# A change to a kernel

A Trainium2 kernel in raw Bass. Each change is traced through the code before it is run; then its result is given, and at the end why.

## The inputs

From the reference program:

~~~python
kernel_name = 'mk_xattn_ffn_d2_seqx_r8_ec6e37'
~~~

The reference program's inputs, by name, type and shape:

~~~text
x: float32 [4, 512, 128]
ctx_1024: float32 [4, 154, 128]
mask_BxS2_if0: int32 [4, 154]
L0_xattn_Wk: float32 [128, 128]
L0_xattn_bk: float32 [128]
L0_xattn_Wv: float32 [128, 128]
L0_xattn_bv: float32 [128]
L0_xattn_Wq: float32 [128, 128]
L0_xattn_bq: float32 [128]
L0_xattn_Woff: float32 [80, 128]
L0_xattn_boff: float32 [80]
L0_xattn_Wo: float32 [128, 128]
L0_xattn_bo: float32 [128]
L0_ffn_gate_w: float32 [32, 128]
L0_ffn_w1: float32 [32, 128, 96]
L0_ffn_w3: float32 [32, 128, 96]
L0_ffn_w2: float32 [32, 96, 128]
L0_ffn_e_bias: float32 [32]
L1_xattn_Wq: float32 [16, 128, 8]
L1_xattn_bq: float32 [16, 8]
L1_xattn_Wk: float32 [16, 128, 8]
L1_xattn_bk: float32 [16, 8]
L1_xattn_Wv: float32 [16, 128, 8]
L1_xattn_bv: float32 [16, 8]
L1_xattn_gamma: float32 [128]
L1_xattn_beta: float32 [128]
L1_ffn_gate_W: float32 [8, 128]
L1_ffn_W_gate: float32 [8, 512, 128]
L1_ffn_W_up: float32 [8, 512, 128]
L1_ffn_W_down: float32 [8, 128, 512]
~~~

## The kernel

This version passes the check below. Parts that the changes do not touch are left out, as marked.

~~~python
import math
from collections import namedtuple
from contextlib import ExitStack
import concourse.bass as bass
from concourse import mybir
F32 = mybir.dt.float32
F32R = mybir.dt.float32r
BF16 = mybir.dt.bfloat16
I32 = mybir.dt.int32
U32 = mybir.dt.uint32
ALU = mybir.AluOpType
ACT = mybir.ActivationFunctionType
AX_X = mybir.AxisListType.X
P = 128
B, S, D = 4, 512, 128
M = 154
H, HD = 16, 8
NK = 5
QT = S // P
GH = 4
NG = H // GH
# ... lines 22 to 30 left out
TOKENS = B * S
# ... lines 32 to 66 left out
XPAIRS, YPAIRS = 6, 3
KV_BANKS = (7, 6)
VALUE_BANKS = (5, 4)
GU_BANKS, ROWS_BANK = (1, 5), 3
TABLE_BANKS = (2, 4)
TABLE_PIECES = 6
TABLE_STEP = 63
EARLY_KEYS_STEP = ALL_STEPS + 2
KEYS_PAIR, VALUES_PAIR, TABLE_PAIR, BANDS_PAIR, SHARES_PAIR, ROWS_PAIR = 0, 1, 1, 9, 17, 20
TAIL_PAIRS = (18, 20, 22, 24)
FILLS_PAIR = 6
SCATTERS_EARLY = 8
GATHERS_PAIR, SUMS_PAIR = 35, 42
XB0, YB0 = 12, 6
SHIFTED = (0, 1, 7, 13, 19)
SCALED = [it for it in range(1, SINK - 1) if it + 1 not in SHIFTED]
K1 = 2
CHUNKS = F1D // P
TILES = K1 * TOKENS // P + E1 - 1
PAD_ROW = K1 * TOKENS
SCALED_RESULTS = tuple((b, (1,)) for b in range(B))
LANES_MADE = 4
GATHERED = [16 * K0 * B // 2] * QT + [0] * 2
XBUFS, YBUFS = 6, 3
PERIOD = 3 * NG
FRONT_FIRST, BACK_LAST = -11, 25
MAX_FIRST = -5
GATHER_FIRST, ADD_FIRST = -22, -14
Q_SLOTS = {-7: 0, -5: 1, -4: 2, -2: 3}
MAX_UNITS = []
for _g in range(NG):
    MAX_UNITS += [("max", _g, 0), ("max", _g, 1)]
    if _g >= 1:
        MAX_UNITS.append(("turn", _g - 1, 0))
# ... lines 101 to 106 stand in the diff
SIDE = {}
for _r in range(FRONT_FIRST, PERIOD * (B - 1) + BACK_LAST + 1):
    for _b in range(B):
        _q = _r - PERIOD * _b
        if _q in (3, 6, 9, 12):
            SIDE["ott", _b, _q // 3 - 1] = len(SIDE)
    for _b in range(B):
        _q = _r - PERIOD * _b
        if _q == -8:
            SIDE["xn2T", _b, 0] = len(SIDE)
        if _q in Q_SLOTS:
            SIDE["q", _b, Q_SLOTS[_q]] = len(SIDE)
        if _q == 23:
            SIDE["xn3T", _b, 0] = len(SIDE)
        if _q == 25:
            SIDE["cost", _b, 0] = len(SIDE)
SPLIT_SLOTS = [25 + n for n in range(10)] + [38 + n for n in range(5)]
EXPERT_LOADS = 8
LOAD_STEPS = [8 + 4 * n for n in range(EXPERT_LOADS)]
N_CONSTS, N_LATE = 16, 19
INDEX_STEP = 17
TABLE_IN_RANGE = "the tile table is made on the chip: row sums of tile counts bounded by the shapes, and an expert held to the last one"
Norm = namedtuple("Norm", "st mv log rstd shift")
_OUTS = [((B, S, D), "float32")]
class Steps:
    def __init__(self, eng, sem):
        self.eng, self.sem, self.n = eng, sem, 0
    def tick(self, ins):
        self.n += 1
        return ins.then_inc(self.sem, 1)
    def settle(self):
        if self.n:
            self.eng.wait_ge(self.sem, self.n)
    def link(self, ins):
        self.tick(ins)
        self.settle()
def seq_kernel(nc, a, out):
    ctx = ExitStack()
    with ctx:
# ... lines 146 to 149 left out
        PS = ctx.enter_context(nc.psum_tensor("PS", [P, 8, 512], F32))
        index = nc.dram_tensor("index", [2, HK, S], BF16).ap()
# ... lines 152 to 156 left out
        pcol = sb("pcol", [P, 10 + GH])
        jmask = sb("jmask", [P, GH])
        jmaskb = sb("jmaskb", [P, GH], BF16)
        locrow = sb("locrow", [HK, S])
# ... lines 161 to 176 left out
        bqk1 = sb("bqk1", [P, 2, NG])
        bmask = sb("bmask", [P, 2, NG])
# ... lines 179 to 213 left out
        xnT = ssb("xnT", [D, S])
        qT = ssb("qT", [D, S])
        dxf = ssb("dxf", [HK, S])
        ibf = ssb("ibf", [HK, S], BF16)
        v0 = ssb("v0", [HK, S])
        v1 = xn0[0:HK].rearrange("p t d -> p (t d)")
        vi = ssb("vi", [HK, S], I32)
# ... lines 221 to 223 left out
        oh = ssb("oh", [P, SLOTS_OH, GH + 1, S], BF16)
        gs = ssb("gs", [P, 2, S])
        mski = gs[0:HK].rearrange("p a s -> p (a s)")[:, 0:B * M].bitcast(I32).rearrange("p (b m) -> p b m", b=B)
        qhg = ssb("qhg", [P, 2, NG, QT, GH * HD])
        dxg = ssb("dxg", [P, 2, NG, NK, QT * GH])
        pk = ssb("pk", [P, NK, 2, QT * GH, HD])
        vv = ssb("vv", [P, 3, QT * GH, HD, NK, 2])
        first_tabs = [vv[:, i].rearrange("p q c k s -> p (q c k s)")[:, 0:S] for i in range(2)]
# ... lines 232 to 237 left out
        ctxT = ssb("ctxT", [D, S])
# ... lines 239 to 253 left out
        Kb2 = ksb("Kb2", [P, B, NG, P], F32R)
        V2d = ksb("V2d", [P, B, NG, P])
        V1 = ksb("V1", [P, B, NG * P])
        NMp = ksb("NMp", [P, 2, QT, P])
        ctailp = ksb("ctailp", [D, B, P])
        p_ctx = ExitStack()
        psb = lambda name, shape, dt=F32: sb(name, shape, dt, p_ctx)
        x0 = psb("x0", [P, XB0, D])
        xT0 = psb("xT0", [D, 2, 2 * P])
        s0 = psb("s0", [I0, 2, 2 * P])
        h0 = psb("h0", [I0, 2, 2 * P])
        y0 = psb("y0", [P, YB0, D])
        tabi1 = psb("tabi1", [1, 2, PART_TILES], I32)
        tsel = psb("tsel", [P, NT * K0 // PARTS, E0])
        apart = psb("apart", [P, 2968])
        tabi0 = psb("tabi0", [1, 2, PART_TILES], I32)
        apart1 = psb("apart1", [P, 80])
        ktmp = psb("ktmp", [P, 2 * B, NG // 2, M])
        khi = psb("khi", [P, 2 * B, NG // 2, M], F32R)
        tn = psb("tn", [P, 4, E0])
        tni = psb("tni", [P, E0], I32)
        tpast = psb("tpast", [P, 2, E0])
        ttab = psb("ttab", [P, 4])
        tsum = psb("tsum", [P, 2, 16 + E0])
        yskip = psb("yskip", [P, PARTS, E0])
        apart2 = psb("apart2", [P, 52])
        wgu0 = psb("wgu0", [D, 2, 2, 2 * I0])
        tabi = (tabi0, tabi1)
        w0 = psb("w0", [D, E0 * 2 * I0])
        wd0 = psb("wd0", [I0, E0 * D])
        p_ctx.close()
        a_ctx = kv_ctx
        asb = lambda name, shape, dt=F32: sb(name, shape, dt, a_ctx)
        qf = asb("qf", [P, 2, NG, S], F32R)
# ... lines 288 to 297 stand in the diff
        pnT = asb("pnT", [D, S])
        xn3T = asb("xn3T", [D, S])
        xn3 = xn1
        with ExitStack() as raw_ctx:
            wg1r = sb("wg1r", [D, E1 * F1D], F32, raw_ctx)
            wu1r = sb("wu1r", [D, E1 * F1D], F32, raw_ctx)
        wg1l = asb("wg1l", [D, E1 * F1D], F32R)
        wu1l = asb("wu1l", [D, E1 * F1D], F32R)
        a_ctx.close()
        top_ctx.close()
        f_ctx = ExitStack()
        fsb = lambda name, shape, dt=F32: sb(name, shape, dt, f_ctx)
        wg1h = fsb("wg1h", [D, E1 * F1D], F32R)
        wu1h = fsb("wu1h", [D, E1 * F1D], F32R)
        wd1 = fsb("wd1", [P, E1 * F1D])
        sR = fsb("sR", [P, NT, E1])
        sE = fsb("sE", [P, NT, E1])
        sG = fsb("sG", [P, NT, E1])
        sQ = fsb("sQ", [P, NT, E1])
        sT = fsb("sT", [P, NT, E1])
        srow = fsb("srow", [P, 4, NT])
        scol = fsb("scol", [P, 6, E1])
        smx = fsb("smx", [E1, 1])
        onesm = fsb("onesm", [P, P])
        keepm = fsb("keepm", [P, NT, E1])
        wdesc = fsb("wdesc", [P, E1])
        rbest = fsb("rbest", [P, 2, NT])
        pick = fsb("pick", [P, K1, NT, E1])
        pickb = fsb("pickb", [P, NT + 1, E1], BF16)
        tcnt = fsb("tcnt", [P, 2, E1])
        tcnti = fsb("tcnti", [P, E1], I32)
        tlow = fsb("tlow", [P, E1, E1])
        tend = fsb("tend", [P, E1])
        pose = fsb("pose", [P, K1, NT, E1])
        posi = fsb("posi", [P, 3, K1 * NT], I32)
        posf = fsb("posf", [P, 2, K1 * NT])
        tiles_of = fsb("tiles_of", [P, K1 * NT, 3, TILES], BF16)
        lane_of = fsb("lane_of", [P, K1 * NT, P], BF16)
        owner = fsb("owner", [1, TILES, E1])
        ownerf = fsb("ownerf", [1, 2, TILES])
        owneri = fsb("owneri", [1, TILES], I32)
        tabv = fsb("tabv", [P, 3, TILES])
        rowi = fsb("rowi", [P, TILES], I32)
        spare = fsb("spare", [P, TILES])
        tok = fsb("tok", [P, TILES], I32)
        dst = fsb("dst", [P, TILES], I32)
        xg = fsb("xg", [P, XBUFS, D])
        xgh = fsb("xgh", [D, 2, P], F32R)
        xgl = fsb("xgl", [D, 2, P], F32R)
        sg1 = fsb("sg1", [P, 2, F1D])
        h1 = fsb("h1", [P, 2, F1D])
        hT1 = fsb("hT1", [P, 2, F1D])
        yo = fsb("yo", [P, YBUFS, D])
        zb = fsb("zb", [P, B, K1, QT, D])
        f_ctx.close()
        names = """consts_in late_in experts0_in consts_made
            var0 rs0 shifts_ready xn0_ready bias_added tails prep_ps prep_read index_ready index_out tab_f tab_split tab_ready
            t2_ready oh_in0 oh_in1 oh_in2 oh_in3 oh_in4 oh_tail oh_main g_ps g_ev pt_ps pt_used vv_used sc_in sc_exp
            pkr_ready sc_raw peak_ready share_ready coef_ready vw_ready comb_done post_ps post_read var1 rs1 xn1_ready scored mask_ready rows_made
# ... lines 357 to 363 stand in the diff
            z_scaled z_in0 z_in1 z_in2 z_in3
            xg_ps xgh_ready xgl_ready gate_ps upp_ps sg1_ready h1_ready hT1_ps hT1_ready y1_ps yo_ready
            sk_row_in sk_row_exp sk_row_ln sk_part_max sk_col_max sk_col_spread sk_col_in sk_col_exp
            sk_part_sum sk_col_sum sk_col_ln sk_col_inv sk_ones""".split()
        assert len(names) == len(set(names))
        s = {n: sem(n) for n in names}
        block = ctx.enter_context(nc.Block())
        INV_SQRT = 1.0 / math.sqrt(HD)
        def prep_use(b, use):
            return len(PREP_USES) * b + PREP_USES.index(use)
        def prep_turn(b, use):
            return prep_use(b, use) if b else FIRST_TURNS.index(use)
        def prep_bank(b, use):
            return PS[:, 4 if b else FIRST_BANKS[use], :]
        def table_slots(b, first, second):
            return ((first if b else "tab1", "tab1", 1), (second if b else "tab0", "tab0", 0))
        def post_use(b, use):
            return len(POST_USES) * b + POST_USES.index(use)
        def steps():
            for g in range(ALL_STEPS + STEPS + POST_LAST + 1 - STEPS):
                yield g
        def parts(g):
            b, n = divmod(g, STEPS)
            preps = [(b + 1, n)] if b + 1 < B and n < PREP_SLOTS else []
            posts = [(b - d, part) for d in (2, 1) if 0 <= b - d < B - 1 for part in POST_SLOTS.get(n + STEPS * (d - 1), ())]
            return preps, posts
        @block.sync
        def _(sp):
            sp.dma_start(XR[:, 0:QT], a["x"][0:1].rearrange("a (t p) d -> p (a t) d", p=P)).then_inc(s["consts_in"], 16)
            consts = [(ident[:], a["ident"]), (wq0[:], a["wq0"]), (bq0[:], a["bq0"]), (bcol[:], a["bcol"]), (cx[:], a["cx"]),
                      (mski[:], a["mask"]),
                      (woff[:], a["woff"]), (pcol[:], a["pcol"]), (jmask[:], a["jmask"]), (locrow[:], a["locrow"]),
                      (wkv[:], a["wkv"]), (bkv[:], a["bkv"]), (vrow[:], a["vrow"]), (vtail[:], a["vtail"]),
                      (bkvp[:], a["bkvp"])]
            assert len(consts) + 1 == N_CONSTS
            for dst_, src in consts:
                sp.dma_start(dst_, src).then_inc(s["consts_in"], 16)
            late = [(XR[:, QT:], a["x"][1:].rearrange("a (t p) d -> p (a t) d", p=P)), (irow[:], a["irow"]), (upper[:], a["upper"]), (bo[:], a["bo"]), (wo[:], a["wo"]), (gw0[:], a["gw0"]),
                    (eb0[:], a["eb0"]), (ebase[:], a["ebase"]), (efill[:], a["ebase"]), (vtailp[:], a["vtailp"]), (lower[:], a["lower"]),
                    (wq1[:], a["wq1"]), (wk1[:], a["wk1"]), (wv1[:], a["wv1"]),
                    (bqk1[:], a["bqk1"]), (bv1[:], a["bv1"]), (gamma[:], a["gamma"]), (beta[:], a["beta"]), (gw1[:], a["gw1"])]
            assert len(late) == N_LATE
            for dst_, src in late:
                sp.dma_start(dst_, src).then_inc(s["late_in"], 16)
            sp.wait_ge(s["consts_made"], 2)
# ... lines 409 to 428 left out
            def spread(g):
# ... lines 430 to 436 left out
                sp.dma_start(oh[:, g % SLOTS_OH, 0:GH, :], rows.unsqueeze(0).to_broadcast([P, GH, S])).then_inc(landed, 16)
                sp.dma_start(oh[:, g % SLOTS_OH, GH, :], rows.unsqueeze(0).to_broadcast([P // GH, GH, S])).then_inc(landed, 16)
# ... lines 439 to 476 left out
            def store_rows(b):
# ... lines 478 to 480 left out
                sp.dma_start(xrows[b * S:(b + 1) * S].rearrange("(t p) d -> p t d", p=P), xn3[:, b % 2]).then_inc(s["xrows_out"], 16)
# ... lines 482 to 487 left out
            sp.wait_ge(s["ot_ps"], B * NG)
            sp.wait_ge(s["ot_ev"], B * NG)
# ... lines 490 to 502 left out
        def _(pool):
            pool.memset(nil[:], 0.0).then_inc(s["consts_made"], 1)
            pool.memset(T2[:], 0.0).then_inc(s["consts_made"], 1)
            pool.memset(rmask[:, QT, :], 0.0).then_inc(s["consts_made"], 1)
            pool.wait_ge(s["consts_in"], 16 * N_CONSTS)
            pool.tensor_copy(jmaskb[:], jmask[:]).then_inc(s["consts_made"], 1)
            c = Steps(pool, s["pool_step"])
            def prep(b, n):
                if n == 0:
                    for i in range(2):
                        if b:
                            pool.wait_ge(s["prep_ps"], prep_use(b - 1, "tab1") + 1)
                        src = cx[:, b, P + i:P + i + 32].unsqueeze(2).to_broadcast([D, 32, GH])
                        pool.tensor_copy(ctail[:, i, :].rearrange("p (r j) -> p r j", j=GH), src).then_inc(s["tails"], 1)
                if n == 3:
                    if b == 0:
                        pool.wait_ge(s["late_in"], 16 * N_LATE)
                        pool.tensor_copy(irowb[:], irow[:]).then_inc(s["consts_made"], 1)
                        pool.tensor_copy(upperb[:], upper[:]).then_inc(s["consts_made"], 1)
                        pool.memset(onesb[:], 1.0).then_inc(s["consts_made"], 1)
                        for i in range(2):
                            pool.tensor_scalar(bmask[:, i], bqk1[:, i], pcol[:, 3 + i:4 + i], None, ALU.mult).then_inc(s["consts_made"], 1)
# ... lines 525 to 557 left out
            def weigh_values(q, half, g):
# ... lines 559 to 562 left out
                w = coef[:, q % 2, mine].rearrange("p q k s -> p q (k s)").unsqueeze(2).to_broadcast([P, QT * GH // 2, HD, NK * 2])
# ... lines 564 to 594 left out
            for z in (V2d[:], NMp[:]):
# ... lines 596 to 651 left out
            def split_expert(n):
# ... lines 653 to 656 left out
                if n % 5 == 0:
                    pool.wait_ge(s["ot_ps"], NG * (n // 5 + 1))
# ... lines 659 to 668 left out
            def unit_reached(r):
                u, part = divmod(r, 3)
                pool.wait_ge(s[("s_b", "s_a", "ot_ps")[part]], u + 1)
# ... lines 672 to 705 left out
        def _(act):
            logs = Steps(act, s["act_step"])
            def deviation(nrm, x, n, ts=slice(0, QT)):
                act.wait_ge(s["var" + x], n)
                logs.link(act.activation(nrm.log[:, ts], nrm.mv[:, ts, 1], ACT.Ln, bias=pcol[:, 8 + GH:9 + GH]))
                act.activation(nrm.rstd[:, ts], nrm.log[:, ts], ACT.Exp, scale=-0.5).then_inc(s["rs" + x], 1)
            def norm_apply(nrm, src, to, b, use):
                act.wait_ge(s["shifts_ready"], SHIFT_USES.index((use, b)) + 1)
                for t in range(QT):
                    last = act.activation(to[:, t, :], src[:, t, :], ACT.Identity, bias=nrm.shift[:, t:t + 1], scale=nrm.rstd[:, t:t + 1])
                return last
            def prep(b, n):
# ... lines 718 to 726 left out
                if n == 4:
                    act.wait_ge(s["prep_ps"], prep_turn(b, "qT") + 1)
                    act.activation(qT[:], prep_bank(b, "qT"), ACT.Identity, bias=bcol[:, 0:1]).then_inc(s["prep_read"], 1)
                if n == 6:
                    act.wait_ge(s["prep_ps"], prep_turn(b, "off") + 1)
                    act.activation(v0[:], prep_bank(b, "off")[0:HK], ACT.Identity, bias=bcol[0:HK, 1:2]).then_inc(s["prep_read"], 1)
            def keys(i):
                act.wait_ge(s["k_ps"], i + 1)
                for j in range(2):
                    g = 2 * (i % 2) + j
                    src, bias = PS[:, KV_BANKS[i % 2], j * 256:j * 256 + M], bqk1[:, 1, g:g + 1]
                    act.activation(ktmp[:, i, j, :], src, ACT.Identity, bias=bias)
                    last = act.activation(khi[:, i, j, :], src, ACT.Identity, bias=bias)
                last.then_inc(s["k_ev"], 1)
            def spread_band(n):
# ... lines 742 to 744 left out
                act.mul(Kbd[:, b, gs_, j, 0:M], ktmp[:, i], pcol[:, 8 + j:9 + j]).then_inc(s["kbd_ready"], 1)
# ... lines 746 to 755 left out
            def post(b, n):
# ... lines 757 to 768 left out
                if n == 16:
                    act.wait_ge(s["post_ps"], post_use(b, "lg") + 1)
                    act.activation(rsc[:], PS[:, 3, 0:QT * E0].rearrange("p (t e) -> p t e", t=QT), ACT.Exp, scale=-1.0)\
                       .then_inc(s["post_read"], 1)
                    act.wait_ge(s["post_read"], post_use(b, "lg") + 1)
                    logs.link(act.activation(rsc[:], rsc[:], ACT.Ln, bias=pcol[:, 6:7]))
                    act.activation(rsc[:], rsc[:], ACT.Exp, scale=-1.0).then_inc(s["scored"], 1)
            def last_post():
# ... lines 777 to 791 left out
                for h, ts in enumerate(HALVES):
                    act.wait_ge(s["post_ps"], first + 6 + h + 1)
                    lg = PS[:, LG_BANKS[h], ts.start * E0:ts.stop * E0].rearrange("p (t e) -> p t e", e=E0)
                    logs.link(act.activation(rsc[:, ts], lg, ACT.Exp, scale=-1.0))
                    logs.link(act.activation(rsc[:, ts], rsc[:, ts], ACT.Ln, bias=pcol[:, 6:7]))
                    act.activation(rsc[:, ts], rsc[:, ts], ACT.Exp, scale=-1.0).then_inc(s["scored"], 1)
# ... lines 798 to 800 left out
            def tail_one_hot(g):
# ... lines 802 to 804 left out
                logs.link(act.activation(tail, tail, ACT.Abs, bias=pcol[:, 1:2], scale=-1.0))
                act.activation(tail, tail, ACT.Relu, bias=pcol[:, 6:7], scale=-1.0).then_inc(s["oh_tail"], 1)
# ... lines 807 to 812 left out
            for g in steps():
# ... lines 814 to 826 left out
                if g > NK and g % NK == 3 and g < ALL_STEPS + NK:
                    q = g // NK - 1
                    act.wait_ge(s["sc_in"], q + 1)
                    act.activation(ee[:], sc[:], ACT.Exp, scale=0.5 * INV_SQRT).then_inc(s["sc_exp"], 1)
# ... lines 831 to 850 left out
                act.wait_ge(s["zeros_made"], 1)
                for j in range(GH):
                    w = slice(32 * j, 32 * j + 32)
                    last = act.copy(V2d[w, b, :, w], bank[w].rearrange("p (g j c) -> p g j c", g=NG, j=GH)[:, :, j, :])
                last.then_inc(s["v_ev"], 1)
            copy_pair(0)
            for m in range(PAIRS + 2):
                if m + 1 < PAIRS:
                    copy_pair(m + 1)
                if m < PAIRS:
                    act.wait_ge(s["gu_ps"], m + 1)
                    if m >= 2:
                        act.wait_ge(s["h0_ready"], m - 1)
                    act.activation(s0[:, m % 2], PS[0:I0, GU_BANKS[m % 2], 0:2 * P], ACT.Silu).then_inc(s["s0_ready"], 1)
                if m >= 2:
                    u = m - 2
                    act.wait_ge(s["y0_ready"], u + 1)
                    part, v = divmod(u, PART_PAIRS)
                    act.dma_start(ys[part][2 * v * P:(2 * v + 2) * P].rearrange("(i p) d -> p i d", i=2),
                                  y0[:, 2 * (u % YPAIRS):2 * (u % YPAIRS) + 2, :]).then_inc(s["tile_out%d" % (u % YPAIRS)], 16)
                if m == KEYS_PAIR:
                    keys(7)
                if m == VALUES_PAIR:
                    values(3)
                if m >= FILLS_PAIR and (m - FILLS_PAIR) % 2 == 0 and (m - FILLS_PAIR) // 2 < (E0 - SP_FILLS) // FILLS_AT_ONCE:
                    if m == FILLS_PAIR:
                        act.wait_ge(s["tables_made"], 3)
                    fill_ends((m - FILLS_PAIR) // 2)
                if 0 <= m - BANDS_PAIR < 4 * B:
                    spread_band(m - BANDS_PAIR)
                if m in TAIL_PAIRS:
                    tail_values(TAIL_PAIRS.index(m))
            act.preload_act_table_set("natural_log_exp_and_others")
# ... lines 884 to 902 stand in the diff
                    if u >= 1:
                        act.wait_ge(s["ot_ps"], u)
                    act.wait_ge(s["s_b"], u + 1)
                    act.activation(Ex[:, 2:4, :], PS[:, 0:2, :], ACT.Exp, scale=INV_SQRT).then_inc(s["e_b"], 1)
                    act.wait_ge(s["s_c"], u + 1)
                    act.activation(Ex2[:], PS[:, 5, :], ACT.Exp, scale=INV_SQRT).then_inc(s["e_c"], 1)
                if part == 1:
                    act.wait_ge(s["s_a"], u + 1)
                    act.activation(Ex[:, 0:2, :], PS[:, 0:2, :], ACT.Exp, scale=INV_SQRT).then_inc(s["e_a"], 1)
                if part == 2:
                    act.wait_ge(s["ot_ps"], u + 1)
                    if u >= 1:
                        act.wait_ge(s["side_ps"], SIDE["ott", (u - 1) // NG, (u - 1) % NG] + 1)
                    act.copy(ots[:], PS[:, 5, :]).then_inc(s["ot_ev"], 1)
            for r in range(FRONT_FIRST, PERIOD * (B - 1) + BACK_LAST + 1):
                for b in range(B):
                    q = r - PERIOD * b
                    if 0 <= q < PERIOD:
                        exponentials(b, q // 3, q % 3)
                for b in range(B):
                    q = r - PERIOD * b
                    if q == -10:
                        deviation(NA, "0", B + b + 1)
                    if q == -8:
                        act.wait_ge(s["side_ps"], SIDE["xn2T", b, 0] + 1)
                        act.copy(pnT[:], PS[:, 4, :]).then_inc(s["side_read"], 1)
                    if q in Q_SLOTS:
                        query(b, Q_SLOTS[q])
                    if q == 15:
                        deviation(NB, "1", B + 1 + b + 1)
                    if q == 21:
                        deviation(NC, "3", b + 1)
                    if q == 23:
                        act.wait_ge(s["side_ps"], SIDE["xn3T", b, 0] + 1)
                        act.copy(xn3T[:], PS[:, 4, :]).then_inc(s["side_read"], 1)
# ... lines 938 to 958 left out
            act.activation(tiles_of[:, :, 1, :], tiles_of[:, :, 0, :], ACT.Identity, scale=pcol[:, 0:1]).then_inc(s["tiles_made"], 1)
# ... lines 960 to 990 left out
        def _(dve):
            dve.wait_ge(s["consts_in"], 16 * N_CONSTS)
            dve.wait_ge(s["consts_made"], 4)
            def norm_stats(c, nrm, src, var, done=0):
                for t in range(done, QT):
                    last = dve.bn_stats(nrm.st[:, t, :], src[:, t, :])
# ... lines 997 to 1000 left out
            def norm_apply(nrm, src, to, x, n):
                dve.wait_ge(s["rs" + x], n)
                for t in range(QT):
                    last = dve.tensor_scalar(to[:, t, :], src[:, t, :], nrm.mv[:, t, 0:1], nrm.rstd[:, t:t + 1], ALU.subtract, ALU.mult)
# ... lines 1005 to 1010 left out
            def prep(b, n):
# ... lines 1012 to 1017 left out
                if b == 0 and n == 5:
                    for i in range(B):
                        c.link(dve.tensor_copy(mskf[:], mski[:, i]))
                        c.link(dve.reduce_sum(len3[:, i, 0:1], mskf[:], AX_X))
# ... lines 1022 to 1026 left out
                if n == 9:
                    dve.wait_ge(s["prep_ps"], prep_turn(b, "qhg") + 1)
                    dve.tensor_tensor(qhg[:, b % 2].rearrange("p g t e -> p t g e"),
                                      prep_bank(b, "qhg").rearrange("p (t g e) -> p t g e", t=QT, g=NG),
                                      bq0[:].rearrange("p (g e) -> p g e", g=NG).unsqueeze(1).to_broadcast([P, QT, NG, GH * HD]),
                                      ALU.add).then_inc(s["prep_read"], 1)
                if n == 7:
                    dve.wait_ge(s["prep_read"], prep_use(b, "off") + 1)
                    c.link(dve.scalar_tensor_tensor(out=v0[:], in0=v0[:], scalar=pcol[0:HK, 2:3], in1=locrow[:], op0=ALU.add, op1=ALU.add))
# ... lines 1036 to 1052 left out
                for i, (at, use, ch) in enumerate(table_slots(b, 11, 13)):
                    if n == at:
# ... lines 1055 to 1064 left out
                        if b:
                            dve.sem_inc(s["prep_read"], 1)
                        elif use == "tab0":
                            dve.sem_inc(s["prep_read"], 2)
# ... lines 1069 to 1080 left out
            def post(b, n):
# ... lines 1082 to 1103 left out
                if n == 20:
                    with nc.allow_low_precision("sums of zeros and ones, at most one"):
                        dve.reduce_sum(rmask[:, 0:QT, :], roh[:].rearrange("p t k e -> p t e k"), AX_X).then_inc(s["mask_ready"], 1)
                if n == 21:
                    w = w0all[:, b * QT:(b + 1) * QT, :]
                    c.link(dve.tensor_tensor(rtmp[:], roh[:], rsc[:].unsqueeze(2).to_broadcast([P, QT, K0, E0]), ALU.mult))
                    c.link(dve.reduce_sum(w, rtmp[:], AX_X))
                    c.link(dve.reduce_sum(rsum[:, 0, :], w, AX_X))
                    c.link(dve.reciprocal(rsum[:, 1, :], rsum[:, 0, :]))
                    c.tick(dve.tensor_tensor(w, w, rsum[:, 1, :].unsqueeze(2).to_broadcast([P, QT, K0]), ALU.mult))
                if n == 23:
# ... lines 1115 to 1119 left out
                    dve.sem_inc(s["post_read"], 1)
# ... lines 1121 to 1124 left out
                    c.link(dve.reduce_sum(rowf[:, mine, :], rtmp[:], AX_X))
                    dve.tensor_copy(row0[:, mine, :], rowf[:, mine, :]).then_inc(s["rows_made"], 1)
                    c.tick(dve.tensor_copy(chosen[:, mine, :], rif[:, :, 0:K0]))
            def last_post():
# ... lines 1129 to 1161 left out
                def masks(ts):
                    with nc.allow_low_precision("sums of zeros and ones, at most one"):
                        dve.reduce_sum(rmask[:, ts, :], roh[:, ts].rearrange("p t k e -> p t e k"), AX_X).then_inc(s["mask_ready"], 1)
                def rows_of(h, ts):
# ... lines 1166 to 1170 left out
                    c.link(dve.reduce_sum(rowf[:, mine, :], rtmp[:, ts], AX_X))
# ... lines 1172 to 1182 left out
            def tile_table(part, n):
# ... lines 1184 to 1198 left out
                if n == 3:
                    c.tick(dve.tensor_copy(ends, sums[:, 16:]))
                    c.link(dve.tensor_scalar(tpast[:, 0, :], sums[:, 16:], pcol[:, 0:1], None, ALU.is_le))
                    c.link(dve.tensor_tensor(tpast[:, 1, :], tpast[:, 0, :], skip, ALU.mult))
                if n == 4:
                    c.tick(dve.reduce_sum(ttab[:, 3:4], tpast[:, 0, :], AX_X))
                    c.link(dve.reduce_sum(ttab[:, 0:1], tpast[:, 1, :], AX_X))
                    c.link(dve.tensor_tensor(ends, ends, ntile, ALU.subtract))
                if n == 5:
                    c.tick(dve.scalar_tensor_tensor(out=yskip[:, part], in0=ends, scalar=-float(P), in1=ebase[:, part], op0=ALU.mult, op1=ALU.add))
                    c.tick(dve.tensor_scalar(ttab[:, 1:2], ttab[:, 3:4], float(E0 - 1), None, ALU.min))
                    c.link(dve.scalar_tensor_tensor(out=ttab[:, 0:1], in0=pcol[:, 0:1], scalar=float(P), in1=ttab[:, 0:1], op0=ALU.mult, op1=ALU.add))
                    if part:
                        c.link(dve.tensor_scalar(ttab[:, 0:1], ttab[:, 0:1], float(part * PART_ROWS), None, ALU.add))
                    dve.sem_inc(s["table_ready"], 1)
# ... lines 1214 to 1217 left out
            def last_shares(n):
# ... lines 1219 to 1222 left out
                if n == 1:
                    c.link(dve.reduce_sum(w, rtmp[:], AX_X))
                if n == 2:
                    c.link(dve.reduce_sum(rsum[:, 0, :], w, AX_X))
                    c.link(dve.reciprocal(rsum[:, 1, :], rsum[:, 0, :]))
                    c.link(dve.tensor_tensor(w, w, rsum[:, 1, :].unsqueeze(2).to_broadcast([P, QT, K0]), ALU.mult))
            def products(points):
                return dve.reduce_sum(pkr[:, points].rearrange("p k s q -> p (k s q)"),
                                      pk[:, points].rearrange("p k s q c -> p (k s q) c"), AX_X)
            def peak(q):
                dve.wait_ge(s["sc_raw"], q + 1)
                dve.reduce_max(sm[:, 0, :], sc[:].rearrange("p k q -> p q k"), AX_X).then_inc(s["peak_ready"], 1)
            def share(q):
                dve.wait_ge(s["sc_exp"], q + 1)
                c.link(dve.reduce_sum(sm[:, 1, :], ee[:].rearrange("p k q -> p q k"), AX_X))
                dve.reciprocal(sm[:, 2, :], sm[:, 1, :]).then_inc(s["share_ready"], 1)
            def combine(q):
# ... lines 1240 to 1243 left out
                dve.reduce_sum(ctok[:, :, g * GH * HD:(g + 1) * GH * HD],
                               vv[:, q % 3].rearrange("p (t j) c k s -> p t (j c) (k s)", t=QT), AX_X).then_inc(s["comb_done"], 1)
            LAST = B * NG - 1
            def last_scores():
# ... lines 1248 to 1253 left out
                c.link(dve.reduce_max(sm[:, 0, :], sc[:].rearrange("p k q -> p q k"), AX_X))
                dve.tensor_tensor(sc[:], sc[:], sm[:, 0, :].unsqueeze(1).to_broadcast([P, NK, QT * GH]), ALU.subtract)\
                   .then_inc(s["sc_in"], 1)
            def last_combine():
# ... lines 1258 to 1260 left out
                c.link(dve.reduce_sum(sm[:, 1, :], ee[:].rearrange("p k q -> p q k"), AX_X))
# ... lines 1262 to 1267 left out
                for ts in HALVES:
                    mine = slice(ts.start * GH, ts.stop * GH)
                    w = coef[:, LAST % 2, mine].rearrange("p q k s -> p q (k s)").unsqueeze(2).to_broadcast([P, 2 * GH, HD, NK * 2])
                    v = vv[:, LAST % 3, mine].rearrange("p q c k s -> p q c (k s)")
                    c.link(dve.tensor_tensor(v, v, w, ALU.mult))
                    dve.reduce_sum(ctok[:, ts, g * GH * HD:(g + 1) * GH * HD],
                                   vv[:, LAST % 3, mine].rearrange("p (t j) c k s -> p t (j c) (k s)", j=GH), AX_X)\
# ... lines 1275 to 1277 left out
            def one_hot(g):
# ... lines 1279 to 1281 left out
                dve.tensor_scalar(main, main, pcol[:, 0:1], None, ALU.is_equal).then_inc(s["oh_main"], 1)
            for g in range(OH_LEAD):
                one_hot(g)
            for g in steps():
# ... lines 1286 to 1289 left out
                if 0 <= m < ALL_STEPS:
# ... lines 1291 to 1295 left out
                    dve.tensor_tensor(pk[:, k], pt[:, 0], qh.unsqueeze(1).to_broadcast([P, 2, QT * GH, HD]), ALU.mult)\
# ... lines 1297 to 1321 left out
            def key_bands(i):
                b, gs_ = i // 2, slice(i % 2 * 2, i % 2 * 2 + 2)
                band = lambda cols, n: pcol[:, 8:8 + n].unsqueeze(1).unsqueeze(3).to_broadcast([P, 2, n, cols])
                dve.wait_ge(s["k_ev"], i + 1)
                dve.scalar_tensor_tensor(out=ktmp[:, i], in0=khi[:, i].bitcast(F32), scalar=pcol[:, 4:5], in1=ktmp[:, i],
# ... lines 1327 to 1330 left out
            def result_rows(part, n):
# ... lines 1332 to 1338 left out
                if n == 2:
                    c.link(dve.reduce_sum(ids[:, mine], tsel[:], AX_X))
# ... lines 1341 to 1367 left out
                    dve.wait_ge(s["gu_ps"], m - 1)
                for i in range(2):
                    last = dve.tensor_copy(wgu0[:, m % 2, i], w0[:, bass.ds(expert[2 * m + i] * (2 * I0), 2 * I0)])
                last.then_inc(s["wgu0_ready"], 1)
            dve.wait_ge(s["experts0_in"], 32 * EXPERT_LOADS)
            expert = experts_of(0)
            copy_weights(0)
            for m in range(PAIRS + 1):
                if m + 1 < PAIRS:
                    copy_weights(m + 1)
                if m % 2 == 0 and m + 2 < PAIRS:
                    expert += experts_of(m + 2)
                if m < PAIRS:
                    dve.wait_ge(s["s0_ready"], m + 1)
                    if m >= 2:
                        dve.wait_ge(s["y0_ps"], m - 1)
                    dve.tensor_tensor(h0[:, m % 2], s0[:, m % 2], PS[0:I0, GU_BANKS[m % 2], 2 * P:4 * P], ALU.mult).then_inc(s["h0_ready"], 1)
                if m >= 1:
                    u = m - 1
                    dve.wait_ge(s["y0_ps"], u + 1)
                    if u >= YPAIRS:
                        dve.wait_ge(s["tile_out%d" % (u % YPAIRS)], 16 * (u // YPAIRS))
                    at = 2 * u % YB0
                    dve.tensor_copy(y0[:, at:at + 2, :], PS[:, ROWS_BANK, 0:2 * P].rearrange("p (i d) -> p i d", i=2)).then_inc(s["y0_ready"], 1)
                if 0 <= m - TABLE_PAIR < TABLE_PIECES:
                    tile_table(1, m - TABLE_PAIR)
                if m == TABLE_PAIR + TABLE_PIECES + 1:
                    tile_table(1, TABLE_PIECES)
                if 0 <= m - BANDS_PAIR + 1 < 2 * B:
                    key_bands(m - BANDS_PAIR + 1)
                if 0 <= m - SHARES_PAIR < 3:
                    last_shares(m - SHARES_PAIR)
                if 0 <= m - ROWS_PAIR < 3 * PARTS:
# ... lines 1401 to 1407 stand in the diff
                        continue
                    u = N_MAX * b + n
                    bank = MAX_BANKS[u % 2]
                    dve.wait_ge(s["mx_ps"], u + 1)
                    if kind == "turn":
                        q = qf[:, b % 2, g, :]
# ... lines 1414 to 1440 stand in the diff
                    dve.wait_ge(s["x3_ready"], b - 1)
                pt = PS[:, 4, :].rearrange("p (t j c) -> p t j c", t=QT, j=GH)
                c.link(dve.reciprocal(rden[:], pt[:, :, :, HD]))
                av = att[:, b % 2, :, g * GH * HD:(g + 1) * GH * HD].rearrange("p t (j c) -> p t j c", j=GH)
                for t in range(QT):
                    last = dve.tensor_tensor(av[:, t], pt[:, t, :, 0:HD], rden[:, t, :].unsqueeze(2).to_broadcast([P, GH, HD]), ALU.mult)
                last.then_inc(s["side_read"], 1)
            for r in range(FRONT_FIRST, PERIOD * (B - 1) + BACK_LAST + 1):
                for b in range(B):
                    q = r - PERIOD * b
                    if q - 1 in Q_SLOTS:
                        split_query(b, Q_SLOTS[q - 1])
                for b in range(B):
                    q = r - PERIOD * b
                    if q in (3, 6, 9, 12):
                        outputs(b, q // 3 - 1)
                for b in range(B):
                    maxima(b, r - PERIOD * b - MAX_FIRST - 1)
                for b in reversed(range(B)):
                    q = r - PERIOD * b
                    rows = XR[:, b * QT:(b + 1) * QT]
                    if q == -11:
                        dve.wait_ge(s["x2_ready"], b + 1)
                        norm_stats(c, NA, rows, "var0", QT - 1 if b == 0 else 0)
                    if q == -9:
                        if b:
                            dve.wait_ge(s["side_read"], SIDE["xn2T", b - 1, 0] + 1)
                        norm_apply(NA, rows, xn2, "0", B + b + 1).then_inc(s["xn2_ready"], 1)
                    if q == 13:
                        dve.wait_ge(s["side_read"], SIDE["ott", b, NG - 1] + 1)
                        norm_stats(c, NB, att[:, b % 2], "var1")
                    if q == 16 and b == B - 1:
                        y = att[:, b % 2]
# ... lines 1474 to 1494 left out
                    if q == 25:
                        dve.wait_ge(s["side_ps"], SIDE["cost", b, 0] + 1)
                        dve.tensor_scalar(CST[:, b * QT:(b + 1) * QT, :], PS[:, 4, 0:QT * E1].rearrange("p (t e) -> p t e", t=QT),
                                          -20.0, None, ALU.mult).then_inc(s["side_read"], 1)
            dve.wait_ge(s["side_read"], len(SIDE))
# ... lines 1500 to 1503 left out
            c.tick(dve.tensor_scalar(spare[:], irow[:, 0:TILES], float(P), pcol[:, 5:6], ALU.mult, ALU.add))
# ... lines 1505 to 1510 left out
            for it in range(SINK):
                if it in SHIFTED:
# ... lines 1513 to 1515 left out
                    c.link(dve.reduce_max(m, sR[:], AX_X))
# ... lines 1517 to 1520 left out
                    if it == 0:
                        dve.reduce_max(scol[:, 0, :], sR[:].rearrange("p t e -> p e t"), AX_X).then_inc(s["sk_part_max"], 1)
                        dve.wait_ge(s["columns_turned"], 3)
                        dve.reduce_max(smx[:], PS[0:E1, 0, 0:P], AX_X).then_inc(s["sk_col_max"], 1)
                    dve.wait_ge(s["sk_row_exp"], SHIFTED.index(it) + 1)
                c.link(dve.reduce_sum(rowsum, sE[:], AX_X))
                if it == SINK - 1:
                    dve.sem_inc(s["sk_row_in"], 1)
# ... lines 1529 to 1538 left out
                dve.reduce_sum(scol[:, 5, :], sE[:].rearrange("p t e -> p e t"), AX_X).then_inc(s["sk_part_sum"], 1)
# ... lines 1540 to 1553 left out
            dve.sem_inc(s["sk_row_in"], 1)
# ... lines 1555 to 1558 left out
            for k in range(K1):
                c.link(dve.reduce_max(rbest[:, 0, :], left[:], AX_X))
                c.link(dve.tensor_tensor(sG[:], left[:], over_experts(rbest[:, 0, :]), ALU.is_equal))
                c.link(dve.tensor_tensor(sG[:], sG[:], desc, ALU.mult))
                c.link(dve.reduce_max(rbest[:, 1, :], sG[:], AX_X))
# ... lines 1564 to 1576 left out
            c.link(dve.reduce_sum(start, tlow[:], AX_X))
# ... lines 1578 to 1583 left out
            with nc.allow_low_precision("sums of one whole number and zeros"):
                c.link(dve.reduce_sum(posi[:, 0, :].rearrange("p (k t) -> p k t", k=K1), pose[:], AX_X))
# ... lines 1586 to 1608 left out
            c.link(dve.reduce_sum(ownerf[:, 0, :], owner[:], AX_X))
# ... lines 1610 to 1650 left out
        def _(pe):
# ... lines 1652 to 1715 left out
            def post(b, n):
# ... lines 1717 to 1740 left out
                if n == 22:
                    pe.wait_ge(s["mask_ready"], b + 1)
                    if b == 0:
                        pe.wait_ge(s["consts_made"], 7)
# ... lines 1745 to 1889 left out
                    for i in range(2):
                        last = pe.matmul(PS[:, ROWS_BANK, i * P:(i + 1) * P], h0[:, u % 2, i * P:(i + 1) * P],
                                         wd0[:, bass.ds(expert[2 * u + i] * D, D)], start=True, stop=True)
                    last.then_inc(s["y0_ps"], 1)
                if m == KEYS_PAIR:
                    keys(7)
                if m == VALUES_PAIR:
                    values(3)
                if m == TABLE_PAIR + TABLE_PIECES:
                    turn_table(1)
                if m in TAIL_PAIRS:
                    tail_values(TAIL_PAIRS.index(m))
            pe.wait_ge(s["xT0_ready"], PAIRS)
            pe.wait_ge(s["h0_ready"], PAIRS)
            pe.wait_ge(s["y0_ready"], PAIRS)
            def side(*use):
                if SIDE[use]:
                    pe.wait_ge(s["side_read"], SIDE[use])
            def maxima(b, j):
                for n, (kind, g, t) in enumerate(MAX_UNITS):
                    if n // 2 - 1 != j:
                        continue
                    u = N_MAX * b + n
                    bank = MAX_BANKS[u % 2]
                    if n == 0:
                        pe.wait_ge(s["key_sums"], 4 * B)
                        pe.wait_ge(s["kbd_ready"], 4 * B)
                    if u >= 2:
                        pe.wait_ge(s["mx_used"], u - 1)
                    elif u == 0:
                        pe.wait_ge(s["v_ev"], 2 * B)
                    if kind == "turn":
                        pe.wait_ge(s["nm_ready"], NG * b + g + 1)
# ... lines 1923 to 1932 stand in the diff
                                             start=True, stop=True)
                    last.then_inc(s["mx_ps"], 1)
            def turn_output(b, g):
                side("ott", b, g)
                pe.wait_ge(s["ot_ev"], NG * b + g + 1)
                for t in range(QT):
                    last = pe.transpose(PS[:, 4, t * P:(t + 1) * P], ots[:, t * P:(t + 1) * P], ident[:])
                last.then_inc(s["side_ps"], 1)
            def first_scores(b, g):
                pe.wait_ge(s["mx_used"], N_MAX * b + MAX_UNITS.index(("turn", g, 0)) + 1)
                for h in range(2, 4):
                    last = pe.matmul(PS[:, h - 2, :], Kbd[:, b, g, h, 0:P], qf[:, b % 2, g, :], start=True, stop=True)
                last.then_inc(s["s_b"], 1)
            def scores(b, g, part):
                u = NG * b + g
                q = qf[:, b % 2, g, :]
                if part == 0:
                    if u == 0:
                        first_scores(0, 0)
                        pe.wait_ge(s["zeros_made"], 4)
                    else:
                        pe.wait_ge(s["ot_ev"], u)
                    pe.matmul(PS[:, 5, :], Kb2[:, b, g, :], q, start=True, stop=True).then_inc(s["s_c"], 1)
                if part == 1:
                    pe.wait_ge(s["e_b"], u + 1)
                    for h in range(2):
                        last = pe.matmul(PS[:, h, :], Kbd[:, b, g, h, 0:P], q, start=True, stop=True)
                    last.then_inc(s["s_a"], 1)
                if part == 2:
                    pe.wait_ge(s["e_a"], u + 1)
                    if u + 1 < B * NG:
                        first_scores(*divmod(u + 1, NG))
                    pe.wait_ge(s["e_c"], u + 1)
# ... lines 1966 to 1969 left out
                    last.then_inc(s["ot_ps"], 1)
            for r in range(FRONT_FIRST, PERIOD * (B - 1) + BACK_LAST + 1):
# ... lines 1972 to 1981 left out
                for b in range(B):
# ... lines 1983 to 1989 left out
                    if q in Q_SLOTS:
                        g = Q_SLOTS[q]
                        side("q", b, g)
                        pe.wait_ge(s["side_read"], SIDE["xn2T", b, 0] + 1)
# ... lines 1994 to 2000 left out
                    if q == 25:
                        side("cost", b, 0)
                        pe.wait_ge(s["side_read"], SIDE["xn3T", b, 0] + 1)
# ... lines 2004 to 2016 left out
            pe.wait_ge(s["consts_made"], 7)
# ... lines 2018 to 2085 left out
def _layout(x, ctx_1024, mask_BxS2_if0, **w):
    import numpy as np
    f = np.float32
    def padded(m, slots, tail=()):
        fill = np.zeros(m.shape[:-1] + (32 - slots * HD,), f)
# ... lines 2091 to 2095 left out
    slot = (p % 32) // HD
# ... lines 2097 to 2107 left out
    a["pcol"] = pc
    a["jmask"] = (p[:, None] % GH == np.arange(GH)).astype(f)
    a["locrow"] = np.tile(np.arange(S, dtype=f), (HK, 1))
# ... lines 2111 to 2138 left out
    a["bqk1"] = np.stack([bq, bk], 1)
# ... lines 2140 to 2170 left out
~~~

## The check

Each version is built for the chip and then run in the instruction-level simulator with its race detector on. The run must end, and the outputs must be finite and agree with the reference within bounds. A version can fail by a data race, a semaphore race, a deadlock, NaN or inf, wrong values, a read of memory that it has not written, or a refusal by the build. The simulator fills memory that was never written with NaN and refuses most reads of bytes that still belong to an earlier tile.

## Change 1, to the kernel above

~~~diff
--- before.py
+++ after.py
@@ -101,6 +101,7 @@
     MAX_UNITS += [("max", _g, 2), ("max", _g, 3)]
 MAX_UNITS.append(("turn", NG - 1, 0))
 MAX_BANKS = (2, 6)
+MAX_COLUMN = 3 * HD + 2
 N_MAX = len(MAX_UNITS)
 def slots_of(r_of_batch):
     return [(b, r_of_batch - PERIOD * b) for b in range(B)]
@@ -288,10 +289,8 @@
         Ex = asb("Ex", [P, GH, S])
         yb = asb("yb", [P, 2, QT, K0, D])
         qhi = asb("qhi", [P, 2, S], F32R)
-        qtmp = asb("qtmp", [P, 2, S])
         Ex2 = asb("Ex2", [P, S])
         ots = asb("ots", [P, S])
-        nmx = asb("nmx", [P, QT, GH])
         rden = asb("rden", [P, QT, GH])
         att = asb("att", [P, 2, QT, D])
         xn2 = asb("xn2", [P, QT, D])
@@ -357,7 +356,7 @@
             tables_made fill_out last_fill_out last_rows_out fetched yrows_made table_ready columns_turned tile_in0 tile_in1 tile_in2 tile_in3 tile_in4 tile_in5
             x0_ps xT0_ready wgu0_ready gu_ps s0_ready h0_ready y0_ps y0_ready tile_out0 tile_out1 tile_out2
             zeros_made k_ps k_ev v_ps v_ev key_sums kbd_ready gathered0 gathered1 gathered2 gathered3 gathered4 gathered5 scattered0 scattered1 scattered2 x2_ready xn2_ready side_ps side_read
-            q_made mx_ps mx_used nm_ready s_a s_b s_c e_a e_b e_c ot_ps ot_ev
+            q_high q_made mx_ps mx_used nm_ready s_a s_b s_c e_a e_b e_c ot_ps ot_ev
             att_normed att_scaled beta_added x3_ready var3 rs3 xn3_ready xrows_out
             pool_step dve_step act_step x_sum out_in
             expert_in experts1_split picked ranked tiles_made lanes_made owners_made tile_table_ps tile_table_made
@@ -884,19 +883,12 @@
             def query(b, g):
                 u = NG * b + g
                 act.wait_ge(s["side_ps"], SIDE["q", b, g] + 1)
-                if b == 0:
-                    if g == 0:
-                        act.wait_ge(s["consts_made"], 9)
-                    else:
-                        act.wait_ge(s["side_read"], SIDE["q", 0, g - 1] + 1)
-                    act.activation(qhi[:, u % 2, :], PS[:, 4, :], ACT.Identity, bias=bmask[:, 0, g:g + 1], scale=pcol[:, 3:4])\
-                       .then_inc(s["q_made"], 1)
-                else:
-                    if u >= NG + 2:
-                        act.wait_ge(s["q_made"], u - 1)
-                    act.activation(qtmp[:, u % 2, :], PS[:, 4, :], ACT.Identity, bias=bqk1[:, 0, g:g + 1])
-                    act.activation(qhi[:, u % 2, :], PS[:, 4, :], ACT.Identity, bias=bmask[:, 0, g:g + 1], scale=pcol[:, 3:4])\
-                       .then_inc(s["side_read"], 1)
+                if u == 0:
+                    act.wait_ge(s["consts_made"], 9)
+                if u >= 2:
+                    act.wait_ge(s["q_made"], u - 1)
+                act.activation(qhi[:, u % 2, :], PS[:, 4, :], ACT.Identity, bias=bmask[:, 0, g:g + 1], scale=pcol[:, 3:4])\
+                   .then_inc(s["q_high"], 1)
             def exponentials(b, g, part):
                 u = NG * b + g
                 if part == 0:
@@ -1401,7 +1393,6 @@
                     result_rows(*divmod(m - ROWS_PAIR, 3))
                 if 0 <= m - SUMS_PAIR < QT * K0:
                     add_result(*divmod(m - SUMS_PAIR, K0))
-            minus = pcol[:, 9 + GH:10 + GH].to_broadcast([P, QT])
             def maxima(b, j):
                 for n, (kind, g, t) in enumerate(MAX_UNITS):
                     if n // 2 - 1 != j:
@@ -1414,27 +1405,25 @@
                         dve.tensor_tensor(q, q.bitcast(F32), PS[:, bank, :], ALU.add).then_inc(s["mx_used"], 1)
                         continue
                     src = PS[:, bank:bank + 2, :].rearrange("p a (j m) -> p (a j) m", j=2)[:, :, 0:M]
-                    dve.reduce_max(nmx[:, t, :], src, AX_X).then_inc(s["mx_used"], 1)
+                    nm = NMp[:, g % 2].rearrange("p t (j c) -> p t j c", j=GH)
+                    dve.reduce_max(nm[:, t, :, MAX_COLUMN], src, AX_X).then_inc(s["mx_used"], 1)
                     if t == QT - 1:
                         dve.wait_ge(s["mx_used"], u + 1)
-                        nm = NMp[:, g % 2].rearrange("p t (j c) -> p t j c", j=GH)
-                        c.link(dve.tensor_tensor(nm[:, :, :, 24].bitcast(F32R), nmx[:], minus.unsqueeze(2).to_broadcast([P, QT, GH]), ALU.mult))
-                        dve.tensor_tensor(nm[:, :, :, 25], nmx[:], nm[:, :, :, 24], ALU.add).then_inc(s["nm_ready"], 1)
+                        c.link(dve.reduce_max(nm[:, :, :, MAX_COLUMN - 2].bitcast(F32R), nm[:, :, :, MAX_COLUMN:MAX_COLUMN + 1], AX_X, negate=True))
+                        dve.reduce_sum(nm[:, :, :, MAX_COLUMN - 1], nm[:, :, :, MAX_COLUMN - 2:MAX_COLUMN + 1:2], AX_X).then_inc(s["nm_ready"], 1)
                         dve.wait_ge(s["nm_ready"], NG * b + g + 1)
             def split_query(b, g):
                 u = NG * b + g
-                if b == 0:
-                    dve.wait_ge(s["q_made"], g + 1)
-                    dve.scalar_tensor_tensor(out=qf[:, 0, g, :], in0=PS[:, 4, :], scalar=bqk1[:, 0, g:g + 1],
-                                             in1=qhi[:, u % 2, :].bitcast(F32), op0=ALU.add, op1=ALU.add).then_inc(s["side_read"], 1)
-                    return
-                dve.wait_ge(s["side_read"], SIDE["q", b, g] + 1)
+                dve.wait_ge(s["q_high"], u + 1)
                 if b == 1 and g == 0:
                     for j in range(YPAIRS):
                         dve.wait_ge(s["tile_out%d" % j], 16 * len(range(j, PAIRS, YPAIRS)))
                 if b >= 2:
                     dve.wait_ge(s["s_a"], NG * (b - 2) + g + 1)
-                dve.tensor_tensor(qf[:, b % 2, g, :], qtmp[:, u % 2, :], qhi[:, u % 2, :].bitcast(F32), ALU.add).then_inc(s["q_made"], 1)
+                dve.scalar_tensor_tensor(out=qf[:, b % 2, g, :], in0=PS[:, 4, :], scalar=bqk1[:, 0, g:g + 1],
+                                         in1=qhi[:, u % 2, :].bitcast(F32), op0=ALU.add, op1=ALU.add).then_inc(s["q_made"], 1)
+                dve.wait_ge(s["q_made"], u + 1)
+                dve.sem_inc(s["side_read"], 1)
             def outputs(b, g):
                 dve.wait_ge(s["side_ps"], SIDE["ott", b, g] + 1)
                 if g == 0 and b >= 2:
@@ -1923,10 +1912,7 @@
                         for t in range(QT):
                             last = pe.transpose(PS[:, bank, t * P:(t + 1) * P], NMp[:, g % 2, t, :], ident[:])
                     else:
-                        if b:
-                            pe.wait_ge(s["q_made"], NG * b + g + 1)
-                        else:
-                            pe.wait_ge(s["side_read"], SIDE["q", 0, g] + 1)
+                        pe.wait_ge(s["q_made"], NG * b + g + 1)
                         for i in range(2):
                             o = PS[:, bank + i, :].rearrange("p (j m) -> p j m", j=2)[:, :, 0:M]
                             last = pe.matmul(o, qf[:, b % 2, g, t * P:(t + 1) * P], Kbd[:, b, g, 2 * i:2 * i + 2, 0:M],
~~~

### Trace

1. The diff, hunk by hunk.
 - Constants: `MAX_COLUMN = 3 * HD + 2` = 26.
 - SBUF: `qtmp` (2*512*4 = 4096 bytes a partition) and `nmx` (4*4*4 = 64 bytes) go. Every later `asb` tensor moves down.
 - Semaphores: `q_high` is new, and `q_made` changes meaning.
 - ACT `query`: one activation from bank 4 into `qhi`, incrementing `q_high`.
 - DVE `minus` is removed.
 - DVE `maxima`: the maxima go straight into `NMp` column 26, then columns 24 and 25 come from reduces.
 - DVE `split_query`: one form for all batches, reading bank 4 and `qhi`, writing `qf`, incrementing `q_made`, then `side_read`.
 - PE `maxima`: one wait on `q_made`.

2. Count of `q_made` and `q_high`. `query(b, g)` and `split_query(b, g)` run in the order u = 4b+g, because `Q_SLOTS` spans -7 to -2 and PERIOD is 12.
 - u=0: ACT waits `side_ps` and `consts_made` 9, then sets `q_high` to 1. DVE waits 1 and sets `q_made` to 1.
 - u=2: ACT reuses `qhi[:, 0]` and waits `q_made` >= 1, which is the DVE read of u=0.
 - u=15: ACT waits `q_made` >= 14, which is u=13 in the same slot.
 Each semaphore's increments are all attached to compute instructions of one engine, so no two different increments can meet one of these waits.

3. Does PSUM bank 4 collide? ACT reads it first, and DVE reads it only after `dve.wait_ge(s["q_high"], u + 1)`, an increment attached to the ACT instruction. PE rewrites the bank only after `side_read` moves. `dve.sem_inc` is a sequencer action, and the Trainium skill warns that such an increment is no completion signal for earlier engine work. The line in front, `dve.wait_ge(s["q_made"], u + 1)`, waits for the completion of the read itself, so the bank is free when `side_read` rises.

4. Can `side_read` be incremented out of turn now that DVE, not ACT, raises it for b >= 1? PE starts a side use only after the preceding one's increment, through `side(...)`. Only one use is outstanding, so one increment is outstanding. The value after use n is n+1 whichever engine raises it.

5. Can the later increment deadlock? For b >= 1 the release moves from ACT at step q to DVE at step q+1. For b=1, with batch 0's step in parentheses:
 - slots are -7 (5), -5 (7), -4 (8), -2 (10); splits are at 6, 8, 9, 11.
 - at 6, PE's next side use is `ott`; DVE runs `split_query` before `outputs`.
 - at 8, PE's query 2 waits on the split of query 1, the first thing DVE does at step 8. That needs DVE through step 7, whose `outputs` and `maxima` rest on PE work no later than step 7 by the printed orders. PE's call of `maxima` is in left-out lines.
 - at 11, batch b-2's `xn3T` (23 - 24 + 12 = 11) follows the split at 11.
 Batch 0 already ran this release pattern. `split_query`'s `s_a` wait, `NG * (b - 2) + g + 1`, belongs to work more than a batch earlier. No cycle shows.

6. Removed waits. ACT's wait for `SIDE["q", 0, g - 1] + 1` protected `qhi` and order; `q_made` >= u-1 covers the slot, and PE's side wait covers the bank. PE's batch-0 wait on `side_read` becomes `q_made >= NG*b+g+1`, the very instruction that writes `qf`. Closed on that line.

7. `NMp` reuse. Writes to slot g%2 now begin at unit ("max", g, 0), not after t=3. The reader of the slot is the turn of g-2. Unit order is max g 0, max g 1, turn g-1, max g 2, max g 3. For g=2, turn 0 was unit 6 and DVE passed `mx_ps` >= 7 there; max (2,0) is unit 9. For b=1, g=0, slot 0 was last read by turn 2 of batch 0, three units before the last (turn 3). DVE waited `mx_ps` for it. PE's turn 1 reads the other slot. The ranges stay apart.

8. The first write against the pool's zeroing of `NMp`. The old first write was at unit 3 (r=-4) and the new one at unit 0 (r=-5). Between them the printed PE code adds no wait on `zeros_made`; `zeros_made` >= 4 comes at scores u=0, r=0. Whatever orders the fill must already precede unit 0: `key_sums`, `kbd_ready` and `v_ev` are awaited at n=0. The fill's own lines are left out, so this stays an inference.

9. The three reduces. `nm[:, t, :, 26]` is [P, 4]; src is [P, 4, 154] reduced to [P, 4]. After `mx_used` >= u+1, all four t are complete. Column 24 gets the negated max rounded to F32R through input [P, 4, 4, 1] and output [P, 4, 4]. `c.link` waits. The slice 24:27:2 takes columns 24 and 26, so column 25 is max - hi, as before. `nm_ready` is attached to that reduce. All are DVE reads of at most one PSUM input.

10. Would the builder refuse an F32R output of a reduce, or `negate=True`? `allow_low_precision` is used elsewhere on sums into bf16 or int32. Here the F32R output belongs to a max of one element, and the sum goes to F32. Whether the check covers max into F32R is unknown; the Trainium skill does not say.

11. Column 26 is now nonzero in `NMp`, so the transpose adds the max to row 32j+26 of `qf`. Does it change scores? It does if row 26 of the keys is nonzero. `padded` fills `32 - slots * HD` with `np.zeros`, then a tail; rows 24 and 25 carry the max terms. The tail's length is left out, but nothing printed puts a value at 26. The products are then finite times zero.

12. Space overlay. `qf` (16384 bytes) and `Ex`, `yb`, `qhi` keep their places, so the early fills of `yb` are unaffected. `Ex2`, `ots`, `rden`, `att`, `xn2`, `pnT`, `xn3T` and the wg1/wu1 tensors drop 4096 to 4160 bytes over `p_ctx` leftovers. Of these, DVE writes `xn2` first, at r=-9, after it has seen `y0_ps` of the last pair. ACT and PE reach their writes after their own loops. The weight load's wait is left out, and so are the sizes that fix exact overlaps with `f_ctx` tensors. `apart` pads are unchanged; no printed conflict appears.

13. Weighing. Query handshake, bank 4 and `NMp` reuse close on printed lines. The open risks are a builder check on the negated F32R reduce and a shifted overlay. The riskiest new access is DVE's bank-4 read for b >= 1, closed by `dve.wait_ge(s["q_made"], u + 1)` ahead of the increment. The forecast is a pass.

Verdict before the run: it passes the check (chance of passing: 71 in 100).

### Result

The version passed the check. It also gave the right result on a Trainium2 chip.

## Why change 1 passed

A near version failed with a data race:

~~~text
PsumBankConflict: PSUM bank conflict (core 0): PE WRITE(PS) and the earlier DVE WRITE(PS) both use PSUM bank 3, partitions 0-31, and nothing orders them: the earlier instruction is DVE instruction #875 and engine PE is only synchronized with DVE instructions through #874.
Prior Instruction I-8291 : DVE TensorReduce wait:S[mx_ps]>=2 out=[dt.float32@PS_set+2036:[[4096, 128], [1, 4]]] in=[dt.float32@PS_set+3072:[[4096, 128], [256, 4], [1, 154]]] op=AluOpType.max axis=AxisListType.X  update:S[mx_used]++1
[cut]
~~~

From that version to this one:

~~~diff
--- before.py
+++ after.py
@@ -102,5 +102,5 @@
 MAX_UNITS.append(("turn", NG - 1, 0))
 MAX_BANKS = (2, 6)
-NMX_COLUMN = S - QT * GH
+MAX_COLUMN = 3 * HD + 2
 N_MAX = len(MAX_UNITS)
 def slots_of(r_of_batch):
@@ -292,5 +292,4 @@
         Ex2 = asb("Ex2", [P, S])
         ots = asb("ots", [P, S])
-        nmx = PS[:, MAX_BANKS[0] + 1, NMX_COLUMN:NMX_COLUMN + QT * GH].rearrange("p (t j) -> p t j", t=QT)
         rden = asb("rden", [P, QT, GH])
         att = asb("att", [P, 2, QT, D])
@@ -1395,5 +1394,4 @@
                 if 0 <= m - SUMS_PAIR < QT * K0:
                     add_result(*divmod(m - SUMS_PAIR, K0))
-            minus = pcol[:, 9 + GH:10 + GH].to_broadcast([P, QT])
             def maxima(b, j):
                 for n, (kind, g, t) in enumerate(MAX_UNITS):
@@ -1408,10 +1406,10 @@
                         continue
                     src = PS[:, bank:bank + 2, :].rearrange("p a (j m) -> p (a j) m", j=2)[:, :, 0:M]
-                    dve.reduce_max(nmx[:, t], src, AX_X).then_inc(s["mx_used"], 1)
+                    nm = NMp[:, g % 2].rearrange("p t (j c) -> p t j c", j=GH)
+                    dve.reduce_max(nm[:, t, :, MAX_COLUMN], src, AX_X).then_inc(s["mx_used"], 1)
                     if t == QT - 1:
                         dve.wait_ge(s["mx_used"], u + 1)
-                        nm = NMp[:, g % 2].rearrange("p t (j c) -> p t j c", j=GH)
-                        c.link(dve.tensor_tensor(nm[:, :, :, 24].bitcast(F32R), nmx, minus.unsqueeze(2).to_broadcast([P, QT, GH]), ALU.mult))
-                        dve.tensor_tensor(nm[:, :, :, 25], nmx, nm[:, :, :, 24], ALU.add).then_inc(s["nm_ready"], 1)
+                        c.link(dve.reduce_max(nm[:, :, :, MAX_COLUMN - 2].bitcast(F32R), nm[:, :, :, MAX_COLUMN:MAX_COLUMN + 1], AX_X, negate=True))
+                        dve.reduce_sum(nm[:, :, :, MAX_COLUMN - 1], nm[:, :, :, MAX_COLUMN - 2:MAX_COLUMN + 1:2], AX_X).then_inc(s["nm_ready"], 1)
                         dve.wait_ge(s["nm_ready"], NG * b + g + 1)
             def split_query(b, g):
~~~

The easiest place to break is where each key maximum is kept. PE writes a max unit u into two PSUM banks and, for the reuse of those banks, waits only `pe.wait_ge(s["mx_used"], u - 1)`, so it may refill banks 2 and 3 for unit 2 once unit 0's reduce has completed.

The near version kept all maxima in a view of bank `MAX_BANKS[0] + 1`, which is bank 3. The message shows unit 1's reduce: `mx_ps` >= 2, input at 3072 (bank 6), output at 2036. That output is bank 3, column 500, the t=1 slot. PE unit 2 waits for `mx_used` >= 1, unit 0 only, which fits "only synchronized with DVE instructions through #874". The PE instruction is not printed; it is likely unit 2's matmul. Its columns in the bank end at 410, so the bytes are disjoint. The Trainium skill's PSUM page makes bank and quadrant the collision unit, whatever the columns.

Here `dve.reduce_max(nm[:, t, :, MAX_COLUMN], src, AX_X)` writes SBUF tensor `NMp`. DVE then touches a unit's banks only to read that unit, or in a turn to read the transposed bank, and the wait on `u - 1` covers exactly that. This version also ran right on a chip; no chip run of the near version is shown.

The trace in hindsight. The forecast was right, but its reasons close only part of the risk. Steps 2, 3 and 7 soundly close the query handshake, bank 4 and slot reuse in `NMp`. No step tests the maxima's banks 2, 3, 6 and 7 against `mx_used` >= u-1; step 9 checks the reduces' shapes and SBUF columns without this.

Step 5 is false in "at 11, batch b-2's `xn3T`": under its b=1 there is no batch -1. The first such meeting is batch 2's split at step 23 with batch 0's `xn3T`. Step 12 is wrong to give PE writes in the overlay: PE writes only PSUM, so in SBUF only its reads of the earlier tensors matter.

Steps 8, 11 and 12 rested partly on left-out lines: the fill's ordering, the tail of `padded` and the weight load's wait. The pass shows no fault there on these runs, and settles step 10: the builder accepts the negated F32R reduce.

To carry over. When a change moves a DVE result into or out of PSUM, check every PE write to that whole bank against the DVE instructions that write and read the result, because a double-buffer wait covers only the units up to the one two back and disjoint columns do not help.
